# A change to a kernel

A Trainium2 kernel in Tile for eight cores. Each change is traced through the code before it is run; then its result is given, and at the end why.

## The inputs

From the reference program:

~~~python
kernel_name = 'mk_seq_postln_d1_jaxref_r2_72dee5'
_drawn_inputs = setup_float32
def setup_float32(seed: int=0):
    np.random.seed(seed)
    _w = jnp.asarray
    def _L0_attn_setup():
        import jax, jax.numpy as jnp
        import numpy as np
        D_MODEL = 512
        NUM_HEADS = 16
        B, S = (1, 2048)
        key = jax.random.key(0)
        kx, kq, kk, kv, ko = jax.random.split(key, 5)
        std = (1.0 / D_MODEL) ** 0.5
        def trunc(k):
            return std * jax.random.truncated_normal(k, -3.0, 3.0, (D_MODEL, D_MODEL), dtype=jnp.float32)
        return {'x': jax.random.normal(kx, (B, S, D_MODEL), dtype=jnp.float32), 'W_Q': trunc(kq), 'W_K': trunc(kk), 'W_V': trunc(kv), 'W_O': trunc(ko)}
    _L0_attn_in = _L0_attn_setup()
    def _L0_ffn_setup():
        import jax, jax.numpy as jnp
        import numpy as np
        B, S, D, E = (2, 1024, 512, 8)
        key = jax.random.key(0)
        ks = jax.random.split(key, 5)
        x = jax.random.normal(ks[0], (B, S, D), dtype=jnp.float32)
        router_w = jax.random.normal(ks[1], (E, D), dtype=jnp.float32) * 0.02
        router_b = jnp.zeros((E,), dtype=jnp.float32)
        expert_w = jax.random.normal(ks[2], (E, D, D), dtype=jnp.float32) * 0.02
        expert_b = jnp.zeros((E, D), dtype=jnp.float32)
        return {'x': x, 'router_w': router_w, 'router_b': router_b, 'expert_w': expert_w, 'expert_b': expert_b}
    _L0_ffn_in = _L0_ffn_setup()
    _d = {'L0_attn_x': _L0_attn_in['x'], 'L0_attn_W_Q': _L0_attn_in['W_Q'], 'L0_attn_W_K': _L0_attn_in['W_K'], 'L0_attn_W_V': _L0_attn_in['W_V'], 'L0_attn_W_O': _L0_attn_in['W_O'], 'L0_ffn_router_w': _L0_ffn_in['router_w'], 'L0_ffn_router_b': _L0_ffn_in['router_b'], 'L0_ffn_expert_w': _L0_ffn_in['expert_w'], 'L0_ffn_expert_b': _L0_ffn_in['expert_b']}
    _x0 = _d['L0_attn_x']
    _d['L0_attn_x'] = jax.random.normal(jax.random.fold_in(jax.random.key(0), 1), (8, 1024, 512), dtype=_x0.dtype)
    del _x0
    return _d
def setup_float32(seed=0):
    import zlib
    import numpy as np
    out = dict(_drawn_inputs(seed))
    spreads = {'L0_ffn_router_b': (0.0, 0.1), 'L0_ffn_expert_b': (0.0, 0.347)}
    factors = {}
    for name, (base, spread) in spreads.items():
        noise = np.random.default_rng([zlib.crc32(name.encode()), seed]).standard_normal(out[name].shape)
        drawn = base * np.exp(spread * noise) if base else spread * noise
        out[name] = jnp.asarray(drawn.astype(out[name].dtype))
    for name, factor in factors.items():
        out[name] = (out[name] * factor).astype(out[name].dtype)
    return out
def setup_inputs():
    return {k: jnp.asarray(v).astype(jnp.bfloat16) for k, v in setup_float32(0).items()}
~~~

## The kernel

This version passes the check below.

~~~python
from collections import deque
from contextlib import ExitStack
from concourse import mybir
import concourse.bass as bass
ALL = ("core_a", "core_b", "hbm")
def input_shard_spec():
    return {
        "L0_attn_x": (ALL, None, None),
        "L0_ffn_expert_w": (ALL, None, None),
    }
GROUPS = [(0, 1, 2, 3), (4, 5)]
GOF = {t: g for g, ts in enumerate(GROUPS) for t in ts}
NGS = [len(ts) + 7 for ts in GROUPS]
NG = max(NGS)
PER = [2.4, 1.4, 1.5, 1.4, 1.4]
BLOCKS = [(0, 256), (256, 256), (512, 256), (768, 128), (896, 128)]
def kernel(tc, ins, outs):
    nc = tc.nc
    bf = mybir.dt.bfloat16
    f32 = mybir.dt.float32
    ACT = mybir.ActivationFunctionType
    ALU = mybir.AluOpType
    AX = mybir.AxisListType
    out = outs[0]
    x = ins["L0_attn_x"].rearrange("b s d -> (b s) d")
    W = [ins["L0_attn_W_" + c] for c in "QKVO"]
    rw, rb = ins["L0_ffn_router_w"], ins["L0_ffn_router_b"]
    ew, eb = ins["L0_ffn_expert_w"], ins["L0_ffn_expert_b"]
    NT = 8
    groups = [list(range(8))]
    with ExitStack() as st:
        cst = st.enter_context(tc.sbuf_pool(name="cst", bufs=1))
        wk = st.enter_context(tc.sbuf_pool(name="wk", bufs=2))
        xgp = st.enter_context(tc.sbuf_pool(name="xgp", bufs=1))
        pp = st.enter_context(tc.sbuf_pool(name="pp", bufs=3))
        ps_s = st.enter_context(tc.psum_pool(name="ps_s", bufs=5))
        ps_m = st.enter_context(tc.psum_pool(name="ps_m", bufs=3))
        dr = st.enter_context(tc.tile_pool(name="dr", bufs=1, space=bass.MemoryType.DRAM))
        ident = cst.tile([128, 128], bf, name="ident")
        ones = cst.tile([128, 128], bf, name="ones")
        desc = cst.tile([128, 8], f32, name="desc")
        mhalf = cst.tile([128, 1], f32, name="mhalf")
        i32 = mybir.dt.int32
        trii = cst.tile([128, 128], bf, name="trii")
        tri = cst.tile([128, 128], bf, name="tri")
        thr = cst.tile([128, 8, 4], f32, name="thr")
        low = cst.tile([128, 8, 8], f32, name="low")
        tix = cst.tile([128, NG, 8], f32, name="tix")
        ohall = cst.tile([128, NT, 8], bf, name="ohall")
        wall = cst.tile([128, NT], f32, name="wall")
        ohpad = cst.tile([128, 2, 128], bf, name="ohpad")
        ebp = cst.tile([128, 512], bf, name="ebp")
        rbb = cst.tile([128, 8], bf, name="rbb")
        xn = cst.tile([128, NT, 512], bf, name="xn")
        wn = cst.tile([128, 4, 4, 512], bf, name="wn")
        en = cst.tile([128, 4, 512], bf, name="en")
        xv = x.rearrange("(t p) d -> p t d", p=128)
        def wv(i):
            return W[i].rearrange("(t p) d -> p t d", p=128)
        nc.sync.dma_start(out=xn[:, 0:2], in_=xv[:, 0:2])
        nc.scalar.dma_start(out=wn[:, 0], in_=wv(0))
        nc.sync.dma_start(out=wn[:, 1], in_=wv(1))
        nc.scalar.dma_start(out=wn[:, 2], in_=wv(2))
        nc.sync.dma_start(out=xn[:, 2:NT], in_=xv[:, 2:NT])
        nc.sync.dma_start(out=wn[:, 3], in_=wv(3))
        nc.sync.dma_start(out=en[:], in_=ew[0].rearrange("(t p) d -> p t d", p=128))
        rwn = cst.tile([8, 512], bf, name="rwn")
        nc.sync.dma_start(out=rwn[:], in_=rw[:, :])
        nc.vector.memset(ebp[:], 0.0)
        nc.sync.dma_start(out=ebp[0:8, :], in_=eb[:, :])
        nc.sync.dma_start(out=rbb[:], in_=rb[:].unsqueeze(0).to_broadcast([128, 8]))
        zer = cst.tile([128, 512], bf, name="zer")
        nc.vector.memset(zer[:], 0.0)
        nc.vector.memset(ones[:], 1.0)
        nc.vector.memset(mhalf[:], -0.5)
        nc.gpsimd.affine_select(out=ident[:], in_=ones[:], pattern=[[-1, 128]], compare_op=ALU.is_equal, fill=0.0, base=0, channel_multiplier=1)
        nc.vector.memset(ohpad[:], 0.0)
        nc.gpsimd.affine_select(out=tri[:], in_=ones[:], pattern=[[1, 128]], compare_op=ALU.is_gt, fill=0.0, base=0, channel_multiplier=-1)
        nc.gpsimd.affine_select(out=trii[:], in_=ones[:], pattern=[[1, 128]], compare_op=ALU.is_ge, fill=0.0, base=0, channel_multiplier=-1)
        nc.vector.memset(low[:], 1.0)
        nc.gpsimd.affine_select(out=low[:], in_=low[:], pattern=[[1, 8], [-1, 8]], compare_op=ALU.is_gt, fill=0.0, base=0, channel_multiplier=0)
        nc.gpsimd.iota(thr[:], pattern=[[0, 8], [128, 4]], base=0, channel_multiplier=0, allow_small_or_imprecise_dtypes=True)
        nc.gpsimd.iota(tix[:], pattern=[[1, NG], [0, 8]], base=0, channel_multiplier=0, allow_small_or_imprecise_dtypes=True)
        nc.gpsimd.iota(desc[:], pattern=[[-1, 8]], base=8, channel_multiplier=0, allow_small_or_imprecise_dtypes=True)
        xT = cst.tile([128, 4, 1024], bf, name="xT")
        wT = cst.tile([128, 4, 4, 512], bf, name="wT")
        eT = cst.tile([128, 4, 512], bf, name="eT")
        eTall = cst.tile([128, 8, 2048], bf, name="eTall")
        rwT = cst.tile([128, 4, 8], bf, name="rwT")
        QK = cst.tile([128, 4, 2, 1024], bf, name="QK")
        V = cst.tile([128, NT, 16, 33], bf, name="V")
        nc.vector.memset(V[:, :, :, 32:33], 1.0)
        rcall = cst.tile([128, NT, 16], f32, name="rcall")
        x1 = cst.tile([128, NT, 512], bf, name="x1")
        gat = [dr.tile([8, 128, 512], bf, name=f"gat{t}")[:] for t in range(3)]
        gat += [wn[:, 0:2].rearrange("p a b f -> p (a b) f"), wn[:, 2:4].rearrange("p a b f -> p (a b) f")]
        gat += [cst.tile([128, 8, 512], bf, name=f"gat{t}")[:] for t in range(5, 8)]
        xs = [dr.tile([n * 128, 512], bf, name=f"xs{g}") for g, n in enumerate(NGS)]
        ys = [dr.tile([n * 128, 512], bf, name=f"ys{g}") for g, n in enumerate(NGS)]
        yg = xn
        sloti = cst.tile([128, NT], i32, name="sloti")
        tei = [cst.tile([128, n], i32, name=f"tei{g}") for g, n in enumerate(NGS)]
        evac = [0]
        def copy_alt(o, i):
            evac[0] += 1
            if evac[0] % 2:
                nc.vector.tensor_copy(o, i)
            else:
                nc.scalar.copy(o, i)
        def transpose4(dst, srcs, cp):
            p = ps_m.tile([128, 4, 128], bf, name="tp", tag="m")
            for j, s in enumerate(srcs):
                nc.tensor.transpose(p[:, j], s, ident[:])
            cp(dst, p[:])
        def do_xT(t, cp):
            transpose4(xT[:, :, t * 128:(t + 1) * 128], [xn[:, t, c * 128:(c + 1) * 128] for c in range(4)], cp)
        def do_wT(i, c, cp):
            transpose4(wT[:, i, c].rearrange("p (t o) -> p t o", t=4), [wn[:, i, t, c * 128:(c + 1) * 128] for t in range(4)], cp)
        def do_qk(hg, t0, n, cp):
            for i0 in range(0, n, 256):
                pq = ps_m.tile([128, 2, 256], f32, name="pq", tag="m")
                ts = slice(t0 + i0, t0 + i0 + 256)
                for i in range(2):
                    for c in range(4):
                        nc.tensor.matmul(pq[:, i], wT[:, i, c, hg * 128:(hg + 1) * 128], xT[:, c, ts], start=c == 0, stop=c == 3)
                cp(QK[:, hg, :, ts], pq[:])
        def do_v(t, cp):
            pv = ps_m.tile([128, 512], f32, name="pv", tag="m")
            for c in range(4):
                nc.tensor.matmul(pv[:], xT[:, c, t * 128:(t + 1) * 128], wT[:, 2, c], start=c == 0, stop=c == 3)
            cp(V[:, t, :, 0:32], pv[:].rearrange("p (h d) -> p h d", h=16))
        vcp = nc.vector.tensor_copy
        st.enter_context(tc.manual_schedule(engines={mybir.EngineType.PE, mybir.EngineType.SP}))
        for t in range(2):
            do_xT(t, copy_alt)
        for i in range(2):
            for c in range(4):
                do_wT(i, c, copy_alt)
        for hg in range(4):
            do_qk(hg, 0, 256, vcp)
        for c in range(4):
            do_wT(2, c, copy_alt)
        for t in range(2):
            do_v(t, vcp)
        with tc.collective(replica_groups=groups, shared_outs=[eTall[:]] + gat, sems=NT + 1) as cc:
            def expert_bcast():
                inc = cc.remote_dma_broadcast_einops(eTall[:], eT[:].rearrange("p c o -> p (c o)"), remote_sem=cc.sems[NT], repeat="R p f -> S p R f")
                cc.wait_inc(cc.sems[NT], inc, acquire=[eTall[:]])
            def do_eT(c):
                transpose4(eT[:, c].rearrange("p (t o) -> p t o", t=4), [en[:, t, c * 128:(c + 1) * 128] for t in range(4)], vcp)
            def do_rwT():
                p = ps_m.tile([128, 4, 8], bf, name="tpr", tag="m")
                for c in range(4):
                    nc.tensor.transpose(p[:, c], rwn[:, c * 128:(c + 1) * 128], ident[0:8, 0:8])
                vcp(rwT[:], p[:])
            def layernorm(dst, h):
                st6 = wk.tile([128, 6], f32, name="st6")
                mv = wk.tile([128, 2], f32, name="mv")
                rs = wk.tile([128, 1], f32, name="rs")
                nc.vector.bn_stats(st6[:], h)
                nc.vector.bn_aggr(mv[:], st6[:])
                nc.vector.tensor_scalar_add(rs[:], mv[:, 1:2], 1e-5)
                nc.gpsimd.tensor_tensor(rs[:], rs[:], mhalf[:], op=ALU.pow)
                nc.vector.tensor_scalar(dst, h, mv[:, 0:1], rs[:], op0=ALU.subtract, op1=ALU.mult)
            yns = {}
            state = {}
            def post_yT(t):
                yT = wk.tile([128, 4, 128], bf, name="yT")
                transpose4(yT[:], [yns[t][:, c * 128:(c + 1) * 128] for c in range(4)], vcp)
                state[t] = dict(yT=yT)
            def post_o(t):
                yT = state[t]["yT"]
                po = ps_m.tile([128, 512], f32, name="po", tag="m")
                for c in range(4):
                    nc.tensor.matmul(po[:], yT[:, c], wT[:, 3, c], start=c == 0, stop=c == 3)
                h = wk.tile([128, 512], f32, name="h")
                nc.vector.tensor_add(h[:], po[:], xn[:, t])
                layernorm(x1[:, t], h[:])
            def post_x1T(t):
                x1T = wk.tile([128, 4, 128], bf, name="x1T", bufs=3)
                transpose4(x1T[:], [x1[:, t, c * 128:(c + 1) * 128] for c in range(4)], vcp)
                state[t]["x1T"] = x1T
            def post_router(t):
                x1T = state[t]["x1T"]
                pl = ps_m.tile([128, 8], f32, name="pl", tag="m")
                for c in range(4):
                    nc.tensor.matmul(pl[:], x1T[:, c], rwT[:, c], start=c == 0, stop=c == 3)
                lg = wk.tile([128, 8], f32, name="lg")
                lmax = wk.tile([128, 1], f32, name="lmax")
                nlm = wk.tile([128, 1], f32, name="nlm")
                ex = wk.tile([128, 8], f32, name="ex")
                sm = wk.tile([128, 1], f32, name="sm")
                oh = wk.tile([128, 8], f32, name="oh", bufs=3)
                m2 = wk.tile([128, 1], f32, name="m2")
                nc.vector.tensor_add(lg[:], pl[:], rbb[:])
                nc.vector.reduce_max(lmax[:], lg[:], axis=AX.X)
                nc.vector.tensor_scalar_mul(nlm[:], lmax[:], -1.0)
                nc.scalar.activation(ex[:], lg[:], ACT.Exp, bias=nlm[:], accum_out=sm[:])
                nc.vector.scalar_tensor_tensor(oh[:], lg[:], lmax[:], desc[:], op0=ALU.is_ge, op1=ALU.mult)
                nc.vector.reduce_max(m2[:], oh[:], axis=AX.X)
                if t in GOF:
                    nc.vector.tensor_scalar(ohall[:, t], oh[:], m2[:], None, op0=ALU.is_equal)
                else:
                    nc.vector.tensor_scalar(oh[:], oh[:], m2[:], None, op0=ALU.is_equal)
                nc.vector.reciprocal(wall[:, t:t + 1], sm[:])
                state[t].update(oh=oh)
            def post_bias(t):
                op = ohpad[:, t % 2]
                nc.vector.tensor_copy(op[:, 0:8], ohall[:, t] if t in GOF else state[t]["oh"][:])
                pt = ps_m.tile([128, 128], bf, name="pt", tag="m")
                nc.tensor.transpose(pt[:], op, ident[:])
                ohT = wk.tile([128, 128], bf, name="ohT")
                vcp(ohT[:], pt[:])
                acc = wk.tile([128, 512], f32, name="acc")
                pb = ps_m.tile([128, 512], f32, name="pb", tag="m")
                nc.tensor.matmul(pb[:], ohT[:], ebp[:], start=True, stop=True)
                if t in GOF:
                    nc.vector.tensor_add(acc[:], pb[:], yg[:, t])
                else:
                    vcp(acc[:], pb[:])
                state[t]["acc"] = acc
            def post_expert(t, e):
                x1T, acc, oh = state[t]["x1T"], state[t]["acc"], state[t]["oh"]
                pe = ps_s.tile([128, 512], f32, name="s") if t == 7 else ps_m.tile([128, 512], f32, name="pe", tag="m")
                for c in range(4):
                    nc.tensor.matmul(pe[:], x1T[:, c], eTall[:, e, c * 512:(c + 1) * 512], start=c == 0, stop=c == 3)
                nc.vector.scalar_tensor_tensor(acc[:], pe[:], oh[:, e:e + 1], acc[:], op0=ALU.mult, op1=ALU.add)
            def post_final(t):
                ot = wk.tile([128, 512], bf, name="ot")
                h2 = wk.tile([128, 512], f32, name="h2")
                nc.vector.scalar_tensor_tensor(h2[:], state[t]["acc"][:], wall[:, t:t + 1], x1[:, t], op0=ALU.mult, op1=ALU.add)
                layernorm(ot[:], h2[:])
                sb = t >= 3
                cc.remote_dma_broadcast_einops(gat[t], ot[:], remote_sem=cc.sems[t], repeat="R p f -> S p R f" if sb else "R p f -> S R p f")
            def post_store(t):
                sb = t >= 3
                cc.wait_inc(cc.sems[t], 16, acquire=[gat[t]])
                o = out[:, t * 128:t * 128 + 128, :]
                nc.sync.dma_start(out=o.rearrange("r p f -> p r f") if sb else o, in_=gat[t])
            def dispatch(g):
                ts = GROUPS[g]
                n, ng = len(ts), NGS[g]
                a, b = ts[0], ts[-1] + 1
                cum = ps_m.tile([128, n + 1, 8], f32, name="cum", tag="m")
                for t in range(n + 1):
                    if t < n:
                        nc.tensor.matmul(cum[:, t], tri[:], ohall[:, a + t], start=t == 0, stop=True, skip_group_check=True)
                    for u in range(t):
                        nc.tensor.matmul(cum[:, t], ones[:], ohall[:, a + u], start=False, stop=t == n and u == n - 1, skip_group_check=True)
                cnt = wk.tile([128, 8, 4], f32, name="cnt", bufs=1)
                T = wk.tile([128, 8], f32, name="T", bufs=1)
                S8 = wk.tile([128, 8, 8], f32, name="S8", bufs=1)
                S = wk.tile([128, 8], f32, name="S", bufs=1)
                En = wk.tile([128, 8], f32, name="En", bufs=1)
                S128 = wk.tile([128, 8], f32, name="S128", bufs=1)
                sl = wk.tile([128, 4, 8], f32, name="sl", bufs=1)
                slot = wk.tile([128, 4], f32, name="slot", bufs=1)
                ti = wk.tile([128, NG, 8], f32, name="ti", bufs=1)
                te = wk.tile([128, NG], f32, name="te", bufs=1)
                nc.vector.tensor_tensor(cnt[:], cum[:, n].unsqueeze(2).to_broadcast([128, 8, 4]), thr[:], op=ALU.is_gt)
                nc.vector.tensor_reduce(T[:], cnt[:], axis=AX.X, op=ALU.add)
                nc.vector.tensor_tensor(S8[:], T[:].unsqueeze(1).to_broadcast([128, 8, 8]), low[:], op=ALU.mult)
                nc.vector.tensor_reduce(S[:], S8[:], axis=AX.X, op=ALU.add)
                nc.vector.tensor_scalar_mul(S128[:], S[:], 128.0)
                nc.vector.tensor_tensor(sl[:, 0:n], cum[:, 0:n], S128[:].unsqueeze(1).to_broadcast([128, n, 8]), op=ALU.add)
                nc.vector.tensor_tensor(sl[:, 0:n], sl[:, 0:n], ohall[:, a:b], op=ALU.mult)
                nc.vector.tensor_reduce(slot[:, 0:n], sl[:, 0:n], axis=AX.X, op=ALU.add)
                nc.vector.tensor_copy(sloti[:, a:b], slot[:, 0:n])
                sc = []
                for t in ts:
                    i = nc.gpsimd.indirect_dma_start(out=xs[g][:, :], out_offset=bass.IndirectOffsetOnAxis(ap=sloti[:, t:t + 1], axis=0), in_=x1[:, t], in_offset=None)
                    for k in sc:
                        tc.declare_no_dep(i.ins, k.ins, reason="the scatters write distinct rows")
                    sc.append(i)
                state["sc", g] = sc
                nc.vector.tensor_add(En[:], S[:], T[:])
                nc.vector.tensor_tensor(ti[:, 0:ng], En[:].unsqueeze(1).to_broadcast([128, ng, 8]), tix[:, 0:ng], op=ALU.is_le)
                nc.vector.tensor_reduce(te[:, 0:ng], ti[:, 0:ng], axis=AX.X, op=ALU.add)
                nc.vector.tensor_scalar_min(te[:, 0:ng], te[:, 0:ng], 7.0)
                nc.vector.tensor_copy(tei[g][:], te[:, 0:ng])
            def gload(g):
                xg = xgp.tile([128, NG, 512], bf, name="xg")
                ng = NGS[g]
                ld = nc.sync.dma_start(out=xg[:, 0:ng], in_=xs[g][:, :].rearrange("(i p) d -> p i d", p=128))
                for k in state["sc", g]:
                    tc.add_manual_dep(ld.ins, k.ins.name, mybir.DependencyInfo(mybir.DependencyClass.Sync, mybir.DependencyReason.DATA), reason="reads the scattered rows")
                state["xg", g] = xg
            def gregs(g):
                _, state["regs", g] = nc.values_load_multi_w_load_instructions(
                    tei[g][0:1, :], engines=(mybir.EngineType.PE,), min_val=0, max_val=7,
                    skip_runtime_bounds_check_because="a count of expert ends clamped to 7")
            def gx(g, i):
                xgT = wk.tile([128, 4, 128], bf, name="xgT", bufs=2)
                transpose4(xgT[:], [state["xg", g][:, i, c * 128:(c + 1) * 128] for c in range(4)], vcp)
                state["g", g, i] = xgT
            def gm(g, i):
                xgT = state["g", g, i]
                r = state["regs", g][i]
                pe = ps_m.tile([128, 512], f32, name="pe", tag="m")
                for c in range(4):
                    nc.tensor.matmul(pe[:], xgT[:, c], eTall[:, bass.ds(r, 1), c * 512:(c + 1) * 512].rearrange("p a f -> p (a f)"), start=c == 0, stop=c == 3)
                ysb = wk.tile([128, 512], bf, name="ysb", bufs=3)
                nc.scalar.copy(ysb[:], pe[:])
                nc.scalar.dma_start(out=ys[g][i * 128:(i + 1) * 128, :], in_=ysb[:])
            def combine(g):
                for t in GROUPS[g]:
                    nc.gpsimd.indirect_dma_start(out=yg[:, t], out_offset=None, in_=ys[g][:, :], in_offset=bass.IndirectOffsetOnAxis(ap=sloti[:, t:t + 1], axis=0))
            def zero_xs():
                for g, n in enumerate(NGS):
                    nc.sync.dma_start(out=xs[g][:, :].rearrange("(i p) d -> p i d", p=128), in_=zer[:].unsqueeze(1).to_broadcast([128, n, 512]))
            def item(cost, f, *a):
                return cost, lambda: f(*a)
            def l_proj(q0, nq):
                ts = range(q0 // 128, (q0 + nq) // 128)
                return ([item(0.3, do_xT, t, vcp) for t in ts] + [item(1.05, do_qk, hg, q0, nq, vcp) for hg in range(4)]
                        + [item(1.05, do_v, t, vcp) for t in ts])
            def l_post(q0, nq):
                ts = range(q0 // 128, (q0 + nq) // 128)
                return ([item(0.3, post_yT, t) for t in ts] + [item(1.05, post_o, t) for t in ts]
                        + [item(0.3, post_x1T, t) for t in ts] + [item(0.2, post_router, t) for t in ts])
            def l_group(g):
                r = [item(0.5, gregs, g), item(0, gload, g), item(0.3, gx, g, 0)]
                for i in range(NGS[g]):
                    if i + 1 < NGS[g]:
                        r.append(item(0.3, gx, g, i + 1))
                    r.append(item(1.05, gm, g, i))
                return r
            def l_out(ts):
                r = []
                for t in ts:
                    r.append(item(0.35, post_bias, t))
                    if t not in GOF:
                        r += [item(1.05, post_expert, t, e) for e in range(8)]
                    r.append(item(0, post_final, t))
                    r.append(item(0, post_store, t))
                return r
            def merge(a, b):
                r, i = [], 0
                for k, v in enumerate(b):
                    r.append(v)
                    while i < len(a) and (i + 1) * len(b) <= (k + 1) * len(a):
                        r.append(a[i])
                        i += 1
                return r + a[i:]
            fill = deque()
            lazy = []
            clk = [0.0, 0.0]
            def lazily(delay, items):
                lazy.extend((clk[0] + delay, c, f) for c, f in items)
            def consume(budget):
                while budget > 0:
                    late = next((v for v in lazy if v[0] <= clk[0]), None)
                    if late and (clk[1] < 0 or not fill):
                        lazy.remove(late)
                        _, c, f = late
                        clk[1] += c
                    elif fill:
                        c, f = fill.popleft()
                        clk[1] = -0.7
                    else:
                        return
                    f()
                    budget -= c
                    clk[0] += c
            def start(g):
                dispatch(g)
                lazily(12, l_group(g) + [item(0, finish, g)])
            def finish(g):
                combine(g)
                lazily(8, l_out(GROUPS[g]))
            for bi, (q0, nq) in enumerate(BLOCKS):
                kpu = 512 // nq
                nkt = (q0 + nq) // 128
                nqt = nq // 128
                B = BLOCKS
                if bi == 0:
                    fill.extend(l_proj(256, 256) + [item(0.3, do_wT, 3, c, vcp) for c in range(4)] + [item(0.3, do_eT, c) for c in range(4)]
                                + [item(0.3, do_rwT), item(0, expert_bcast), item(0, zero_xs)])
                elif bi == 1:
                    fill.extend(merge(l_post(*B[0]), l_proj(512, 256)))
                elif bi == 2:
                    fill.extend(merge(l_post(*B[1]) + [item(0.5, start, 0)], l_proj(768, 256)))
                elif bi == 3:
                    fill.extend(l_post(*B[2]) + [item(0.5, start, 1)])
                elif bi == 4:
                    fill.extend(l_post(*B[3]) + [item(0, lambda: lazily(0, l_out((6,))))])
                per = PER[bi]
                for a in range(nqt):
                    yns[q0 // 128 + a] = wk.tile([128, 512], bf, name="yn", bufs=4)
                pend = None
                def av(hg, yp, kts, Ps, last):
                    for i, kt in enumerate(kts):
                        o0 = max(0, kt * 128 - q0)
                        for h in range(4):
                            for a in range(o0 // 128, nqt):
                                nc.tensor.matmul(yp[:, a, h], Ps[:, h, i * nq + a * 128 - o0:i * nq + a * 128 - o0 + 128], V[:, kt, hg * 4 + h],
                                                 start=kt == 0 and h == 0 and a == 0, stop=kt == nkt - 1 or (a == 0 and nqt == 2 and kt == nkt - 2), skip_group_check=True)
                    if last:
                        t0 = q0 // 128
                        rc = rcall[:, t0:t0 + nqt, hg * 4:hg * 4 + 4].unsqueeze(3)
                        nc.vector.reciprocal(rc, yp[:, :, :, 32:33])
                        for a in range(nqt):
                            nc.vector.tensor_tensor(yns[t0 + a][:, hg * 128:(hg + 1) * 128].rearrange("p (h d) -> p h d", h=4), yp[:, a, :, 0:32],
                                                    rcall[:, t0 + a, hg * 4:hg * 4 + 4].unsqueeze(2).to_broadcast([128, 4, 32]), op=ALU.mult)
                for hg in range(4):
                    yp = None
                    for k0 in range(0, nkt, kpu):
                        kts = list(range(k0, min(nkt, k0 + kpu)))
                        ss = []
                        for h in range(4):
                            s = ps_s.tile([128, 512], f32, name="s")
                            ss.append(s)
                        n = 0
                        for i, kt in enumerate(kts):
                            o0 = max(0, kt * 128 - q0)
                            n = i * nq + nq - o0
                            for h in range(4):
                                r = h * 32
                                nc.tensor.matmul(ss[h][:, i * nq:n], QK[r:r + 32, hg, 1, kt * 128:(kt + 1) * 128],
                                                 QK[r:r + 32, hg, 0, q0 + o0:q0 + nq], start=True, stop=True, tile_position=(r, 0))
                        Ps = pp.tile([128, 4, 512], bf, name="P")
                        for h in range(4):
                            nc.scalar.activation(Ps[:, h, 0:n], ss[h][:, 0:n], ACT.Exp, scale=float(32 ** -0.5))
                        for i, kt in enumerate(kts):
                            if kt * 128 >= q0:
                                v = Ps[:, :, i * nq:i * nq + 128]
                                nc.vector.tensor_tensor(v, v, trii[:].unsqueeze(1).to_broadcast([128, 4, 128]), op=ALU.mult)
                        clk[0] += 1.0
                        consume(per)
                        if pend is not None:
                            av(*pend)
                        if yp is None:
                            yp = ps_m.tile([128, nqt, 4, 33], f32, name="yp", tag="m")
                        pend = (hg, yp, kts, Ps, kts[-1] == nkt - 1)
                av(*pend)
                while bi < 4 and fill:
                    consume(0.1)
            fill.extend(l_post(*B[4]) + [item(0, lambda: lazily(0, l_out((7,))))])
            while fill or lazy:
                c = clk[0]
                consume(1.0)
                clk[0] = max(clk[0], c + 1.0)
~~~

## The check

Each version is built for the chip and then run in the instruction-level simulator with its race detector on. The run must end, and the outputs must be finite and agree with the reference within bounds. A version can fail by a data race, a semaphore race, a deadlock, NaN or inf, wrong values, a read of memory that it has not written, or a refusal by the build. The simulator fills memory that was never written with NaN and refuses most reads of bytes that still belong to an earlier tile. Tile gives a tile its slot at its first write; tiles of one tag take their slots in the order in which the code first writes them, while other ready work may be reordered; a deadlock over slots is found when the kernel is built. The race detector takes semaphore waits and drains, with what follows from them, as order. Queue order serves between TensorE's matmuls and transposes, except in the row-tile case below; on another engine it does not order a compute instruction's write after an earlier compute instruction's read, whatever the distance. It also counts as data races, when nothing orders them, two engines on one PSUM bank and 32-partition quadrant, reads included; two matmuls from different row tiles of one tiling mode into one bank and quadrant; and two Pool instructions in which different Q7 cores both read or both write the same 16 partitions, the cores being counted from each operand's start partition. A wait on an engine's compute instruction covers its earlier compute instructions. Most reads of SBUF or PSUM bytes last written under another tensor's name are refused, padding included.

## Change 1, to the kernel above

~~~diff
--- before.py
+++ after.py
@@ -2,6 +2,8 @@
 from contextlib import ExitStack
 from concourse import mybir
 import concourse.bass as bass
+from concourse.libnrt import ArmIdentity
+from concourse.replica_groups import get_dma_mask_from_physical
 ALL = ("core_a", "core_b", "hbm")
 def input_shard_spec():
     return {
@@ -14,6 +16,10 @@
 NG = max(NGS)
 PER = [2.4, 1.4, 1.5, 1.4, 1.4]
 BLOCKS = [(0, 256), (256, 256), (512, 256), (768, 128), (896, 128)]
+BY_LOGICAL = {a.logical: a for a in (ArmIdentity(k, n=128) for k in range(128))}
+def mask_to_0(arm, r):
+    base = arm.logical - arm.logical % 8
+    return get_dma_mask_from_physical(int(BY_LOGICAL[base + r]), int(BY_LOGICAL[base]))
 def kernel(tc, ins, outs):
     nc = tc.nc
     bf = mybir.dt.bfloat16
@@ -92,7 +98,7 @@
         nc.vector.memset(V[:, :, :, 32:33], 1.0)
         rcall = cst.tile([128, NT, 16], f32, name="rcall")
         x1 = cst.tile([128, NT, 512], bf, name="x1")
-        gat = [dr.tile([8, 128, 512], bf, name=f"gat{t}")[:] for t in range(3)]
+        gat = [dr.tile([8, 128, 512], bf, name=f"gat{t}")[:].rearrange("r p f -> p r f") for t in range(3)]
         gat += [wn[:, 0:2].rearrange("p a b f -> p (a b) f"), wn[:, 2:4].rearrange("p a b f -> p (a b) f")]
         gat += [cst.tile([128, 8, 512], bf, name=f"gat{t}")[:] for t in range(5, 8)]
         xs = [dr.tile([n * 128, 512], bf, name=f"xs{g}") for g, n in enumerate(NGS)]
@@ -227,16 +233,22 @@
                 nc.vector.scalar_tensor_tensor(acc[:], pe[:], oh[:, e:e + 1], acc[:], op0=ALU.mult, op1=ALU.add)
             def post_final(t):
                 ot = wk.tile([128, 512], bf, name="ot")
-                h2 = wk.tile([128, 512], f32, name="h2")
+                h2 = wk.tile([128, 512], f32, name="h")
                 nc.vector.scalar_tensor_tensor(h2[:], state[t]["acc"][:], wall[:, t:t + 1], x1[:, t], op0=ALU.mult, op1=ALU.add)
                 layernorm(ot[:], h2[:])
-                sb = t >= 3
-                cc.remote_dma_broadcast_einops(gat[t], ot[:], remote_sem=cc.sems[t], repeat="R p f -> S p R f" if sb else "R p f -> S R p f")
+                for arm in tc.SwitchCoreId([mybir.EngineType.Pool], n=128):
+                    r = arm.logical % 8
+                    if r == 0:
+                        cc.wait_inc(cc.sems[t], sum(mask_to_0(arm, k).bit_count() for k in range(1, 8)), acquire=[gat[t][:, 1:8]])
+                    else:
+                        to = BY_LOGICAL[arm.logical - r]
+                        cc.remote_dma(gat[t][:, r], ot[:], remote_sem=cc.sems[t], pid=to.pa.pnc, routing_id=arm.pa.rid, dma_engine_mask=mask_to_0(arm, r))
+                state["ot", t] = ot
             def post_store(t):
-                sb = t >= 3
-                cc.wait_inc(cc.sems[t], 16, acquire=[gat[t]])
-                o = out[:, t * 128:t * 128 + 128, :]
-                nc.sync.dma_start(out=o.rearrange("r p f -> p r f") if sb else o, in_=gat[t])
+                for arm in tc.SwitchCoreId([mybir.EngineType.SP], n=128):
+                    if arm.logical % 8 == 0:
+                        nc.sync.dma_start(out=out[0, t * 128:t * 128 + 128, :], in_=state["ot", t][:])
+                        nc.sync.dma_start(out=out[1:8, t * 128:t * 128 + 128, :].rearrange("r p f -> p r f"), in_=gat[t][:, 1:8])
             def dispatch(g):
                 ts = GROUPS[g]
                 n, ng = len(ts), NGS[g]
~~~

### Trace

1. The diff in order.
 - Imports: `ArmIdentity` and `get_dma_mask_from_physical`.
 - `BY_LOGICAL` and `mask_to_0`: host-side tables for 128 logical ids, and an engine mask for a transfer from rank r to rank 0 of its group of eight.
 - `gat[0..2]`: the DRAM tiles become "p r f" views.
 - `h2` now carries the name "h", the name of the tile in `post_o`. Pool `wk`, two slots, [128, 512] f32.
 - `post_final`: the broadcast to all cores becomes a per-core switch on Pool. Rank 0 waits on `cc.sems[t]`, and ranks 1 to 7 send `ot` to rank 0's `gat[t][:, r]`. `ot` is kept in `state`.
 - `post_store`: the wait on all cores goes. A switch on SP stores `ot` to `out[0]` and `gat[t][:, 1:8]` to `out[1:8]`, on rank 0 only.

2. Shapes of the views. For t=0 the tile [8, 128, 512] viewed "p r f" is [128, 8, 512], so `gat[t][:, r]` is [128, 512], as `ot` is. For t=3, `wn[:, 0:2]` is [128, 2, 4, 512], giving [128, 8, 512] with 8 = 2·4. For t=5 to 7 the tiles are [128, 8, 512] directly. All eight entries now index alike. `out[1:8, t*128:t*128+128, :]` rearranged is [128, 7, 512] and matches `gat[t][:, 1:8]`. `out[0, ...]` is [128, 512] and matches `ot[:]`, both bf16. The shapes agree.

3. Shared name "h". Could two live `h` tiles and an `h2` hold the slots in a cycle? `h` in `post_o` is written by `tensor_add`, then read by `bn_stats` and the last `tensor_scalar` of `layernorm`, all inside one call. `h2` is written by `scalar_tensor_tensor` and read in its own `layernorm` in the same way. No tile of the tag stays live past its call, and each call's remaining reads need `st6`, `mv` and `rs`, which end in that call too, and in `post_final` also a slot of `ot`, which step 9 takes up. The third tile waits for the first one's last read, which depends on nothing later. Sizes are equal at 2 KiB per partition, so the pool shrinks by 4 KiB. No cycle.

4. Semaphore arithmetic. Rank 0 waits for `sum(mask_to_0(arm, k).bit_count() for k in range(1, 8))`. Sender r uses `mask_to_0(arm, r)`. `base` is `arm.logical - arm.logical % 8` in both, so for one group sender k computes the mask the receiver counts: for k=1, 4 and 7 the arguments are the physical ids of base+k and base on both sides. The Trainium skill says each participating SDMA engine's last descriptor posts a +1, so a masked transfer contributes its mask's bit count if all its engines take part. 128 partitions divide by any power-of-two engine count. In the old form a total of 16 over eight sources gives two each, which is the same kind of count.

5. Could the wait pass on a partial set? Only the seven senders touch `cc.sems[t]`, each once per t, and the wait asks for the whole sum, so it cannot pass before the last engine of the last sender. `sems=NT + 1` gives index 0 to 7 for tiles and 8 for the experts. Each t occurs in exactly one `post_final`: groups (0,1,2,3) and (4,5), then 6, then 7. There is no second round on any semaphore.

6. Does rank 0 blocking its Pool queue hang anything? On rank 0 `cc.wait_inc` now sits on Pool, ahead of later `pow` operations, scatters and combines. Ranks 1 to 7 need from rank 0 only its expert weights, sent by `expert_bcast` in the first fill list, and whatever readiness rank 0 owes for `gat`. `expert_bcast` runs in block 0, and the first `post_final` comes much later, after a gather depends on matmuls with `eTall`. Senders never wait in `post_final` for rank 0's result. Rank 0 is thus only slower, and the wait for tile t depends on work the seven others reach on their own.

7. Can a sender overwrite `wn` on rank 0 while it is still transposed? `gat[4]` covers `wn[:, 2:4]`; `do_wT(3, c)` is issued in block 0 inside the collective, after it opened. The buffers stay in `shared_outs`, and rank 0 names the written part by `acquire=[gat[t][:, 1:8]]`. How the collective turns that into readiness towards the senders is not printed. By data, a peer sends t=4 after its own group work, and it cannot finish that without rank 0's expert; but rank 0's `expert_bcast` follows `do_wT(3)` and `do_eT` in the list, and PE runs in written order. The expert broadcast needs `eT`, written from transposes that PE runs after those of `wn[:, 3]`. The `wn` transposes are therefore complete on PE before rank 0's experts can leave, which leaves no late reader of `wn` for `gat[3]` or `gat[4]`; the TensorE page states that MATMULs start and complete in program order.

8. Row 0 of `gat[t]` on rank 0 is no longer written by anybody. Is it read? The store takes `gat[t][:, 1:8]` only, and row 0 comes from `state["ot", t]`. The acquire covers 1:8 too. No unwritten byte is read, nor is one read under the name `wn`.

9. The store on SP. Rank 0's SP read of `gat[t][:, 1:8]` follows the Pool acquire of the same range, so Tile has a cross-engine dependency to turn into a semaphore. `ot` has two slots: its readers are the remote DMA on ranks 1 to 7 and the SP store on rank 0. Both are traced accesses of the tile, so the third `ot` waits for them. The SP store follows `post_final` in the same `l_out` list, directly, so SP's manual order does not hold the slot for a later item.

10. Legality of operands. The remote destinations are SBUF or DRAM, never PSUM. No cast occurs, and no transposing DMA exists to meet the remote writes. `to.pa.pnc` names the receiver; `arm.pa.rid` is the sender's routing id, the two cores belonging to one aligned group of eight, that is one chip.

11. Which core's `out` is compared? Before, every core stored all eight rows; now only logical id multiples of eight do. The outputs on ranks 1 to 7 stay unwritten. The printed lines carry an `input_shard_spec` but no statement about outputs. If every replica were compared, this would give NaN; the lines do not settle it, and a replicated result taken from the first core is consistent with them.

12. Weighing. The counts, shapes, slots and ordering close. The riskiest new access is the remote write into rank 0's `wn` as `gat[4]`, closed by the order `do_wT(3)` before `do_eT` before `expert_bcast`. What stays open is whether the unwritten outputs of the other ranks are examined, and the builder's handling of a switch around an acquire. The forecast is a pass, with NaN in the unwritten outputs as the main alternative.

Verdict before the run: it passes the check (chance of passing: 66 in 100).

### Result

The version passed the check.

## Why change 1 passed

A near version read memory that it had not written, or went out of bounds:

~~~text
concourse.bass_interp.WorkerFailure: Worker process crashed during simulation: 2 (exit code 1), 3 (exit code 1), 4 (exit code 1), 5 (exit code 1), 6 (exit code 1), 7 (exit code 1), 8 (exit code 1)
Worker 2 raised RuntimeError: Attempt to read data for sbuf tensor gat6_170 (id: 35) accessed memory that's uninitialized
(The other workers' errors are in this exception's `raised`, and on stderr.)
~~~

From that version to this one:

~~~diff
--- before.py
+++ after.py
@@ -246,6 +246,8 @@
                 state["ot", t] = ot
             def post_store(t):
-                nc.sync.dma_start(out=out[0, t * 128:t * 128 + 128, :], in_=state["ot", t][:])
-                nc.sync.dma_start(out=out[1:8, t * 128:t * 128 + 128, :].rearrange("r p f -> p r f"), in_=gat[t][:, 1:8])
+                for arm in tc.SwitchCoreId([mybir.EngineType.SP], n=128):
+                    if arm.logical % 8 == 0:
+                        nc.sync.dma_start(out=out[0, t * 128:t * 128 + 128, :], in_=state["ot", t][:])
+                        nc.sync.dma_start(out=out[1:8, t * 128:t * 128 + 128, :].rearrange("r p f -> p r f"), in_=gat[t][:, 1:8])
             def dispatch(g):
                 ts = GROUPS[g]
~~~

The riskiest place is the read of `gat[t][:, 1:8]`. After the change only logical ids that are multiples of eight receive anything in `gat[t]`: the other arms run `cc.remote_dma(gat[t][:, r], ot[:], ...)` towards rank 0 and announce no count of their own. On cores 1 to 7 no send lands in that core's own `gat[t]`: `gat[3]` and `gat[4]` still hold the loaded weights of `wn`, and the other six were never written.

The line that keeps this right is `if arm.logical % 8 == 0:` inside the SP switch of `post_store`. The near version issued both stores on every core. Its message fits: workers 2 to 8, seven of the eight, crashed, and worker 2 read `gat6_170`, one of the tiles that `cst` allocates for t = 5 to 7 and that a non-receiving core never fills. The crashed workers are likely ranks 1 to 7.

On rank 0 the read is covered by the other half: `cc.wait_inc(..., acquire=[gat[t][:, 1:8]])` makes that core's later reads of the range wait for the announced count, the sum of the seven senders' masks. By the settled rule, a dependent after the join, even in a second switch, waits for the largest count over the arms, here rank 0's. Row 0 is stored from `state["ot", t]`, so unwritten `gat[t][:, 0]` is never read.

On a chip. No chip run of this version is shown, and a pass in the simulator leaves that open.

The trace in hindsight. Right forecast. Steps 5, 8 and 9 close rank 0's side, but no step states the main risk: that on cores 1 to 7 no peer fills `gat[t]`, so the SP guard is what prevents the read. Step 11 sees the guard only as a doubt about unwritten outputs; the pass settles that doubt.

Step 6 is false: "on rank 0 `cc.wait_inc` now sits on Pool, ahead of later `pow` operations" and "Rank 0 is thus only slower". By default the call executes nothing and holds no engine; later accesses of the acquired range wait.

Step 9's "Pool acquire" has the same error. Step 4's even split of 16 is right: two per sender. Step 7 says readiness is not printed and argues from PE order; that stays not run on its own.

To carry over. To carry over: when an all-core broadcast becomes a gather to one core, check that every read of the receive buffer is confined to the core that is written, and that its acquire covers the rows read.
